# Seven-product (Winograd) output projection for the second attention layer, with PSUM banks and SBUF tags rearranged to make room

A Trainium2 kernel in Tile, reviewed for correctness before it was run.

## The reference

~~~python
import numpy as np
import jax
import jax.numpy as jnp
def _softmax(x, axis=-1):
    return jax.nn.softmax(x, axis=axis)
def _gelu(x):
    return jax.nn.gelu(x, approximate=True)
def _silu(x):
    return jax.nn.silu(x)
def _sigmoid(x):
    return jax.nn.sigmoid(x)
def _layernorm(x, axis=-1, eps=1e-05):
    m = jnp.mean(x, axis=axis, keepdims=True)
    v = jnp.var(x, axis=axis, keepdims=True)
    return (x - m) / jnp.sqrt(v + eps)
def _scatter_add(tgt, idx, src, axis=0):
    return tgt.at[idx].add(src)
def _segment_sum(src, seg, n):
    return jax.ops.segment_sum(src, seg, n)
kernel_name = 'mk_seq_postln_d2_jaxref_r8_2a2c57'
def setup_inputs(seed: int=0):
    np.random.seed(seed)
    _w = jnp.asarray
    def _L0_attn_setup():
        import jax, jax.numpy as jnp
        import numpy as np
        B, S, H = (1, 256, 512)
        NH = 32
        Q_LORA, KV_LORA = (192, 64)
        QK_NOPE, QK_ROPE = (128, 64)
        Q_HEAD = QK_NOPE + QK_ROPE
        V_HEAD = 128
        key = jax.random.key(seed)
        ks = jax.random.split(key, 12)
        def lin(k, out_d, in_d):
            s = 1.0 / np.sqrt(in_d)
            return jax.random.uniform(k, (out_d, in_d), jnp.float32, -s, s)
        return {'hidden_size': jax.random.normal(ks[0], (B, S, H), jnp.float32), 'Wq_c': lin(ks[1], Q_LORA, H), 'bq_c': jnp.zeros((Q_LORA,), jnp.float32), 'Wq_up': lin(ks[2], NH * Q_HEAD, Q_LORA), 'bq_up': jnp.zeros((NH * Q_HEAD,), jnp.float32), 'Wkv_c': lin(ks[3], KV_LORA + QK_ROPE, H), 'bkv_c': jnp.zeros((KV_LORA + QK_ROPE,), jnp.float32), 'Wkv_up': lin(ks[4], NH * (QK_NOPE + V_HEAD), KV_LORA), 'bkv_up': jnp.zeros((NH * (QK_NOPE + V_HEAD),), jnp.float32), 'Wo': lin(ks[5], H, V_HEAD), 'bo': jnp.zeros((H,), jnp.float32)}
    _L0_attn_in = _L0_attn_setup()
    def _L0_ffn_setup():
        import jax, jax.numpy as jnp
        import numpy as np
        B, S, H, I = (4, 256, 512, 1376)
        def _dequant(wq, scale):
            return wq.astype(jnp.float32) * scale[:, None]
        key = jax.random.key(seed)
        ks = jax.random.split(key, 7)
        x = jax.random.normal(ks[0], (B, S, H), dtype=jnp.float32)
        gate_wq = jax.random.randint(ks[1], (I, H), -128, 128, dtype=jnp.int32)
        up_wq = jax.random.randint(ks[2], (I, H), -128, 128, dtype=jnp.int32)
        down_wq = jax.random.randint(ks[3], (H, I), -128, 128, dtype=jnp.int32)
        gate_scale = jax.random.uniform(ks[4], (I,), dtype=jnp.float32) * 0.01 + 0.0001
        up_scale = jax.random.uniform(ks[5], (I,), dtype=jnp.float32) * 0.01 + 0.0001
        down_scale = jax.random.uniform(ks[6], (H,), dtype=jnp.float32) * 0.01 + 0.0001
        return {'x': x, 'gate_wq': gate_wq, 'up_wq': up_wq, 'down_wq': down_wq, 'gate_scale': gate_scale, 'up_scale': up_scale, 'down_scale': down_scale}
    _L0_ffn_in = _L0_ffn_setup()
    def _L1_attn_setup():
        import jax, jax.numpy as jnp
        import numpy as np
        H = 32
        DN = 128
        DR = 64
        DV = 128
        DQ = DN + DR
        HID = 512
        NEG_INF = -1e+30
        key = jax.random.key(seed)
        k0, k1, k2, k3 = jax.random.split(key, 4)
        B, S = (4, 128)
        hidden_states = jax.random.normal(k0, (B, S, HID), dtype=jnp.float32)
        wq = jax.random.normal(k1, (HID, H * DQ), dtype=jnp.float32) * 0.02
        wkv = jax.random.normal(k2, (HID, H * (DN + DV) + DR), dtype=jnp.float32) * 0.02
        wo = jax.random.normal(k3, (H * DV, HID), dtype=jnp.float32) * 0.02
        return {'hidden_states': hidden_states, 'wq': wq, 'wkv': wkv, 'wo': wo}
    _L1_attn_in = _L1_attn_setup()
    def _L1_ffn_setup():
        import jax, jax.numpy as jnp
        import numpy as np
        import math
        E, DK, R = (8, 32, 16)
        SCALING = 16.0 / 16.0
        key = jax.random.key(seed)
        ks = jax.random.split(key, 7)
        Bt, S, Din, Dout = (4, 256, 512, 512)
        x = jax.random.normal(ks[0], (Bt, S, Din), jnp.float32)
        W = jax.random.normal(ks[1], (Dout, Din), jnp.float32) * 0.02
        b = jnp.zeros((Dout,), jnp.float32)
        Wq = jax.random.normal(ks[2], (E * DK, Din), jnp.float32) * 0.02
        Wk = jax.random.normal(ks[3], (E * DK, Din), jnp.float32) * 0.02
        A = jax.random.normal(ks[4], (E, R, Din), jnp.float32) * 0.02
        Bm = jax.random.normal(ks[5], (E, Dout, R), jnp.float32) * 0.02
        return {'x': x, 'W': W, 'b': b, 'Wq': Wq, 'Wk': Wk, 'A': A, 'Bm': Bm}
    _L1_ffn_in = _L1_ffn_setup()
    _d = {'L0_attn_hidden_size': _L0_attn_in['hidden_size'], 'L0_attn_Wq_c': _L0_attn_in['Wq_c'], 'L0_attn_bq_c': _L0_attn_in['bq_c'], 'L0_attn_Wq_up': _L0_attn_in['Wq_up'], 'L0_attn_bq_up': _L0_attn_in['bq_up'], 'L0_attn_Wkv_c': _L0_attn_in['Wkv_c'], 'L0_attn_bkv_c': _L0_attn_in['bkv_c'], 'L0_attn_Wkv_up': _L0_attn_in['Wkv_up'], 'L0_attn_bkv_up': _L0_attn_in['bkv_up'], 'L0_attn_Wo': _L0_attn_in['Wo'], 'L0_attn_bo': _L0_attn_in['bo'], 'L0_ffn_gate_wq': _L0_ffn_in['gate_wq'], 'L0_ffn_up_wq': _L0_ffn_in['up_wq'], 'L0_ffn_down_wq': _L0_ffn_in['down_wq'], 'L0_ffn_gate_scale': _L0_ffn_in['gate_scale'], 'L0_ffn_up_scale': _L0_ffn_in['up_scale'], 'L0_ffn_down_scale': _L0_ffn_in['down_scale'], 'L1_attn_wq': _L1_attn_in['wq'], 'L1_attn_wkv': _L1_attn_in['wkv'], 'L1_attn_wo': _L1_attn_in['wo'], 'L1_ffn_W': _L1_ffn_in['W'], 'L1_ffn_b': _L1_ffn_in['b'], 'L1_ffn_Wq': _L1_ffn_in['Wq'], 'L1_ffn_Wk': _L1_ffn_in['Wk'], 'L1_ffn_A': _L1_ffn_in['A'], 'L1_ffn_Bm': _L1_ffn_in['Bm']}
    _x0 = _d['L0_attn_hidden_size']
    _d['L0_attn_hidden_size'] = jax.random.normal(jax.random.fold_in(jax.random.key(seed), 1), (4, 256, 512), dtype=_x0.dtype)
    del _x0
    return _d
def reference(L0_attn_hidden_size, L0_attn_Wq_c, L0_attn_bq_c, L0_attn_Wq_up, L0_attn_bq_up, L0_attn_Wkv_c, L0_attn_bkv_c, L0_attn_Wkv_up, L0_attn_bkv_up, L0_attn_Wo, L0_attn_bo, L0_ffn_gate_wq, L0_ffn_up_wq, L0_ffn_down_wq, L0_ffn_gate_scale, L0_ffn_up_scale, L0_ffn_down_scale, L1_attn_wq, L1_attn_wkv, L1_attn_wo, L1_ffn_W, L1_ffn_b, L1_ffn_Wq, L1_ffn_Wk, L1_ffn_A, L1_ffn_Bm):
    def _L0_attn_ref(hidden_size, Wq_c, bq_c, Wq_up, bq_up, Wkv_c, bkv_c, Wkv_up, bkv_up, Wo, bo):
        import jax, jax.numpy as jnp
        import numpy as np
        B, S, H = (1, 256, 512)
        NH = 32
        Q_LORA, KV_LORA = (192, 64)
        QK_NOPE, QK_ROPE = (128, 64)
        Q_HEAD = QK_NOPE + QK_ROPE
        V_HEAD = 128
        b, s, _ = hidden_size.shape
        q_c = hidden_size @ Wq_c.T + bq_c
        q = (q_c @ Wq_up.T + bq_up).reshape(b, s, NH, Q_HEAD).transpose(0, 2, 1, 3)
        kv = hidden_size @ Wkv_c.T + bkv_c
        kv_nope, kv_rope = (kv[..., :KV_LORA], kv[..., KV_LORA:])
        kvu = (kv_nope @ Wkv_up.T + bkv_up).reshape(b, s, NH, QK_NOPE + V_HEAD).transpose(0, 2, 1, 3)
        k_nope, v = (kvu[..., :QK_NOPE], kvu[..., QK_NOPE:])
        k_rope = jnp.broadcast_to(kv_rope[:, None, :, :], (b, NH, s, QK_ROPE))
        k = jnp.concatenate([k_nope, k_rope], axis=-1)
        scores = jnp.einsum('bhqd,bhkd->bhqk', q, k) / np.sqrt(Q_HEAD)
        attn = jax.nn.softmax(scores, axis=-1)
        o = jnp.einsum('bhqk,bhkv->bhqv', attn, v)
        out = jnp.einsum('bhsv,Hv->bsH', o, Wo) + bo
        return out
    def _L0_ffn_ref(x, gate_wq, up_wq, down_wq, gate_scale, up_scale, down_scale):
        import jax, jax.numpy as jnp
        import numpy as np
        B, S, H, I = (4, 256, 512, 1376)
        def _dequant(wq, scale):
            return wq.astype(jnp.float32) * scale[:, None]
        gate_w = _dequant(gate_wq, gate_scale)
        up_w = _dequant(up_wq, up_scale)
        down_w = _dequant(down_wq, down_scale)
        gate = jax.nn.silu(jnp.einsum('bsh,ih->bsi', x, gate_w))
        up = jnp.einsum('bsh,ih->bsi', x, up_w)
        intermediate = gate * up
        return jnp.einsum('bsi,hi->bsh', intermediate, down_w)
    def _L1_attn_ref(hidden_states, wq, wkv, wo):
        import jax, jax.numpy as jnp
        import numpy as np
        H = 32
        DN = 128
        DR = 64
        DV = 128
        DQ = DN + DR
        HID = 512
        NEG_INF = -1e+30
        B, S, D = hidden_states.shape
        q = jnp.einsum('bsd,de->bse', hidden_states, wq).reshape(B, S, H, DQ)
        kv = jnp.einsum('bsd,de->bse', hidden_states, wkv)
        k = kv[..., :H * DN].reshape(B, S, H, DN)
        v = kv[..., H * DN:H * (DN + DV)].reshape(B, S, H, DV)
        scale = DQ ** (-0.5)
        scores = jnp.einsum('bqhd,bkhd->bhqk', q[..., :DN], k) * scale
        causal = jnp.tril(jnp.ones((S, S), dtype=bool))
        scores = jnp.where(causal[None, None], scores, NEG_INF)
        probs = jax.nn.softmax(scores, axis=-1)
        attn = jnp.einsum('bhqk,bkhd->bqhd', probs, v).reshape(B, S, H * DV)
        return jnp.einsum('bse,ed->bsd', attn, wo)
    def _L1_ffn_ref(x, W, b, Wq, Wk, A, Bm):
        import jax, jax.numpy as jnp
        import numpy as np
        import math
        E, DK, R = (8, 32, 16)
        SCALING = 16.0 / 16.0
        Bt, S, Din = x.shape
        result = jnp.einsum('bsi,oi->bso', x, W) + b
        q = jnp.einsum('bsi,ni->bsn', x, Wq).reshape(Bt, S, E, DK)
        k = jnp.einsum('bsi,ni->bsn', x, Wk).reshape(Bt, S, E, DK)
        scores = jnp.einsum('bsed,bsed->bse', q, k) / math.sqrt(DK)
        w = jax.nn.softmax(scores, axis=-1)
        h = jnp.einsum('bsi,eri->bser', x, A)
        combined = jnp.einsum('bse,bser,eor->bso', w, h, Bm) * SCALING
        return result + combined
    x = L0_attn_hidden_size
    x = _layernorm(x + _L0_attn_ref(x, L0_attn_Wq_c, L0_attn_bq_c, L0_attn_Wq_up, L0_attn_bq_up, L0_attn_Wkv_c, L0_attn_bkv_c, L0_attn_Wkv_up, L0_attn_bkv_up, L0_attn_Wo, L0_attn_bo), axis=-1)
    x = _layernorm(x + _L0_ffn_ref(x, L0_ffn_gate_wq, L0_ffn_up_wq, L0_ffn_down_wq, L0_ffn_gate_scale, L0_ffn_up_scale, L0_ffn_down_scale), axis=-1)
    x = _layernorm(x + _L1_attn_ref(x, L1_attn_wq, L1_attn_wkv, L1_attn_wo), axis=-1)
    x = _layernorm(x + _L1_ffn_ref(x, L1_ffn_W, L1_ffn_b, L1_ffn_Wq, L1_ffn_Wk, L1_ffn_A, L1_ffn_Bm), axis=-1)
    return x
_drawn_inputs = setup_inputs
def setup_inputs(seed=0):
    import zlib
    import numpy as np
    out = dict(_drawn_inputs(seed))
    spreads = {'L0_attn_bq_c': (0.0, 0.8),
     'L0_attn_bq_up': (0.0, 0.8),
     'L0_attn_bkv_c': (0.0, 0.1),
     'L0_attn_bkv_up': (0.0, 0.1),
     'L0_attn_bo': (0.0, 0.1),
     'L1_ffn_b': (0.0, 0.1)}
    factors = {'L1_attn_wq': 4.038,
     'L1_ffn_Wq': 8.0,
     'L1_ffn_Wk': 8.0,
     'L1_ffn_A': 4.771,
     'L1_ffn_Bm': 4.776}
    for name, (base, spread) in spreads.items():
        noise = np.random.default_rng([zlib.crc32(name.encode()), seed]).standard_normal(out[name].shape)
        drawn = base * np.exp(spread * noise) if base else spread * noise
        out[name] = jnp.asarray(drawn.astype(out[name].dtype))
    for name, factor in factors.items():
        out[name] = (out[name] * factor).astype(out[name].dtype)
    return out
~~~

## The kernel before

This version passed the check below.

~~~python
import math
from contextlib import ExitStack, contextmanager
import concourse.bass as bass
import concourse.tile as tile
from concourse import mybir
from concourse._compat import with_exitstack
from concourse.masks import make_identity
F32 = mybir.dt.float32
I32 = mybir.dt.int32
AF = mybir.ActivationFunctionType
ALU = mybir.AluOpType
AX = mybir.AxisListType
PSUM = bass.MemoryType.PSUM
P = 128
B, S, D = 4, 256, 512
N = B * S
NT = N // P
DC = D // P
NH = 32
GH = 4
NG = NH // GH
DN, DR, DV = 128, 64, 128
RQ, RKV = 192, 64
RQ2 = RQ // 2
I = 1376
IW = [min(P, I - c) for c in range(0, I, P)]
NI = len(IW)
E, DK, R = 8, 32, 16
EPS = 1e-5
NEG = -1e30
QSCALE = 1.0 / math.sqrt(DN + DR)
@with_exitstack
def tile_decoder2(ctx: ExitStack, tc: tile.TileContext, a: dict, out: bass.AP):
    nc = tc.nc
    const = ctx.enter_context(tc.tile_pool(name="const", bufs=1))
    small = ctx.enter_context(tc.tile_pool(name="small", bufs=4))
    ps = {}
    @contextmanager
    def banks(name, **bufs):
        with tc.tile_pool(name=name, bufs=1, space=PSUM) as pool:
            ps["pool"], ps["bufs"] = pool, bufs
            yield
    def bank(tag, shape=(P, 512)):
        return ps["pool"].tile(list(shape), F32, tag=tag, name=f"ps_{tag}", bufs=ps["bufs"][tag])
    def wload(tag, shape, src):
        t = wts.tile(shape, F32, tag=tag, name=f"w_{tag}")
        nc.sync.dma_start(out=t, in_=src)
        return t
    def mm(o, pairs):
        for i, (l, r) in enumerate(pairs):
            nc.tensor.matmul(o, l, r, start=(i == 0), stop=(i == len(pairs) - 1))
    ident = const.tile([P, P], F32, name="ident")
    make_identity(nc, ident)
    mask = const.tile([P, 2, P], F32, name="mask")
    nc.gpsimd.memset(mask, 0.0)
    nc.gpsimd.affine_select(
        out=mask, in_=mask, pattern=[[0, 2], [-1, P]], compare_op=ALU.is_ge,
        fill=NEG, base=0, channel_multiplier=1,
    )
    x = const.tile([P, NT, D], F32, name="x")
    xT = const.tile([P, DC, N], F32, name="xT")
    fb = const.tile([P, D], F32, name="fb")
    gsc = const.tile([P, NI], F32, name="gsc")
    usc = const.tile([P, NI], F32, name="usc")
    def layernorm(t, transposed=True):
        xt = x[:, t, :]
        st = small.tile([P, 6], F32, name="st")
        nc.vector.bn_stats(st, xt)
        mv = small.tile([P, 2], F32, name="mv")
        nc.vector.bn_aggr(mv, st)
        ve = small.tile([P, 1], F32, name="ve")
        nc.vector.tensor_scalar(ve, mv[:, 1:2], EPS, None, ALU.add)
        sd = small.tile([P, 1], F32, name="sd")
        nc.scalar.activation(sd, ve, AF.Sqrt)
        rs = small.tile([P, 1], F32, name="rs")
        nc.vector.reciprocal(rs, sd)
        nc.vector.tensor_scalar(xt, xt, mv[:, 0:1], rs, ALU.subtract, ALU.mult)
        if transposed:
            tp = bank("t", (P, DC, P))
            for d in range(DC):
                nc.tensor.transpose(tp[:, d, :], x[:, t, d * P:(d + 1) * P], ident)
            nc.vector.tensor_copy(xT[:, :, t * P:(t + 1) * P], tp)
    NP = NH // 2
    FP = 4
    LW = DR + RKV + 1
    ps0 = ExitStack()
    ps0.enter_context(banks("ps0", p=2, s=2, t=2, o=2))
    with tc.tile_pool(name="l0", bufs=1) as l0, tc.tile_pool(name="l0b", bufs=2) as l0b:
        wkn = l0.tile([P, NH, RKV + 1], F32, name="wkn")
        nc.sync.dma_start(out=wkn, in_=a["wkn"])
        wm = l0.tile([RQ2 + 1, 2, NH, LW], F32, name="wm")
        def load_qn(g):
            t = l0b.tile([P, GH, RQ + 1], F32, tag="wqn", name="wqn", bufs=3)
            nc.sync.dma_start(out=t, in_=a["wqn"][:, g * GH:(g + 1) * GH, :])
            return t
        wqc = l0.tile([P, DC, RQ], F32, name="wqc")
        wkvc = l0.tile([P, DC, DR + RKV], F32, name="wkvc")
        cb = l0.tile([P, 3], F32, name="cb")
        wvl = l0.tile([P, NP, DV], F32, name="wvl")
        bv = l0.tile([P, NH], F32, name="bv")
        wo0 = l0.tile([P, D], F32, name="wo0")
        for g in range(NG):
            wqn = load_qn(g)
            if g == 1:
                nc.sync.dma_start(out=wqc, in_=a["wqc"])
                nc.sync.dma_start(out=wkvc, in_=a["wkvc"])
                nc.sync.dma_start(out=cb[:RQ2, 0:2], in_=a["bqc"])
                nc.sync.dma_start(out=cb[:, 2:3], in_=a["bkvc"])
            if g >= 4:
                nc.sync.dma_start(out=xT[:, g - 4, :], in_=a["xT"][:, g - 4, :])
            heads = slice(g * GH, (g + 1) * GH)
            for m in range(2):
                rows_m = RQ2 + m
                pj = bank("p", (P, GH, RKV + 1))
                for hh in range(GH):
                    mm(pj[:rows_m, hh, :], [
                        (wqn[:, hh, m * RQ2:m * RQ2 + rows_m], wkn[:, g * GH + hh, :])
                    ])
                if m == 0:
                    nc.scalar.copy(wm[:rows_m, m, heads, DR:], pj[:rows_m])
                else:
                    nc.vector.tensor_copy(wm[:rows_m, m, heads, DR:], pj[:rows_m])
        nc.sync.dma_start(out=wm[:RQ2, 0, :, :DR], in_=a["wqr0"])
        nc.sync.dma_start(out=wm[:, 1, :, :DR], in_=a["wqr1"])
        nc.sync.dma_start(out=bv, in_=a["bv"])
        nc.sync.dma_start(out=wvl, in_=a["wvl"])
        nc.sync.dma_start(out=x, in_=a["x"])
        bo = l0.tile([P, D], F32, name="bo")
        nc.sync.dma_start(out=bo, in_=a["rows"][:, 0, :])
        nc.sync.dma_start(out=fb, in_=a["rows"][:, 2, :])
        nc.sync.dma_start(out=wo0, in_=a["wo0"])
        nc.sync.dma_start(out=gsc, in_=a["gsc"])
        nc.sync.dma_start(out=usc, in_=a["usc"])
        qcT = l0.tile([RQ2 + 1, 2, N], F32, name="qcT")
        kT = l0.tile([P, N], F32, name="kT")
        cN = l0.tile([P, NT, RKV], F32, name="cN")
        nc.vector.memset(qcT[RQ2:RQ2 + 1, 1, :], 1.0)
        for hf in range(2):
            cols = bass.ts(hf, 512)
            for m in range(2):
                pj = bank("p")
                mm(pj[:RQ2], [(wqc[:, c, m * RQ2:(m + 1) * RQ2], xT[:, c, cols]) for c in range(DC)])
                nc.vector.tensor_scalar(qcT[:RQ2, m, cols], pj[:RQ2], cb[:RQ2, m:m + 1], None, ALU.add)
            pj = bank("p")
            mm(pj, [(wkvc[:, c, :], xT[:, c, cols]) for c in range(DC)])
            nc.vector.tensor_scalar(kT[:, cols], pj, cb[:, 2:3], None, ALU.add)
        qh = {}
        def q_unit(h, hf):
            if h not in qh:
                qh[h] = l0b.tile([P, N], F32, tag=f"qh{h % 2}", name=f"qh{h}")
            cols = bass.ts(hf, 512)
            pj = bank("p")
            mm(pj, [
                (wm[:RQ2, 0, h, :P], qcT[:RQ2, 0, cols]),
                (wm[:, 1, h, :P], qcT[:, 1, cols]),
            ])
            nc.scalar.activation(qh[h][:, cols], pj, AF.Copy, scale=QSCALE)
        for u in [(h, hf) for h in range(2) for hf in range(2)]:
            q_unit(*u)
        beta = l0.tile([P, NT, NH], F32, name="beta")
        for t in range(NT):
            toks = bass.ts(t, P)
            pj = bank("p", (P, NH))
            mm(pj, [
                (qcT[:RQ2, 0, toks], wm[:RQ2, 0, :, P]),
                (qcT[:, 1, toks], wm[:, 1, :, P]),
            ])
            nc.scalar.activation(beta[:, t, :], pj, AF.Copy, scale=QSCALE)
        for t in range(NT):
            tp = bank("t", (P, P))
            nc.tensor.transpose(tp, kT[:, bass.ts(t, P)], ident)
            nc.vector.tensor_copy(cN[:, t, :], tp[:, DR:])
        for t in range(NT):
            nc.gpsimd.tensor_tensor(x[:, t, :], x[:, t, :], bo, ALU.add)
        bvs = l0.tile([P, 1], F32, name="bvs")
        nc.vector.tensor_reduce(bvs, bv, AX.X, ALU.add)
        oacc = l0.tile([P, N], F32, name="oacc")
        def scores0(j, b):
            keys = bass.ts(b, S)
            scs = []
            for h in (2 * j, 2 * j + 1):
                sc = bank("s", (P, 2, S))
                for qt in range(2):
                    mm(sc[:, qt, :], [(qh[h][:, bass.ts(2 * b + qt, P)], kT[:, keys])])
                scs.append(sc)
            nmx = small.tile([P, 2, 2], F32, name="nmx")
            for i, sc in enumerate(scs):
                nc.vector.tensor_reduce(nmx[:, i, :], sc, AX.X, ALU.max, negate=True)
            be = beta[:, 2 * b:2 * b + 2, 2 * j:2 * j + 2].rearrange("p t h -> p h t")
            nmb = small.tile([P, 2, 2], F32, name="nmb")
            nc.vector.tensor_tensor(nmb, nmx, be, ALU.subtract)
            bias = small.tile([P, 2, 2], F32, name="ebias")
            nc.vector.tensor_tensor(bias, nmb, be, ALU.add)
            pr = l0b.tile([P, 2, 2, S], F32, tag="pr", name="pr")
            sm = small.tile([P, 2, 2], F32, name="sm")
            for i, sc in enumerate(scs):
                for qt in range(2):
                    nc.scalar.activation(
                        pr[:, i, qt, :], sc[:, qt, :], AF.Exp, bias=bias[:, i, qt:qt + 1],
                        accum_out=sm[:, i, qt:qt + 1],
                    )
            return pr, sm
        def softmax0(pr, sm):
            rc = small.tile([P, 2, 2], F32, name="rc")
            for i in range(2):
                nc.vector.reciprocal(rc[:, i, :], sm[:, i, :])
                for qt in range(2):
                    nc.vector.tensor_scalar(
                        pr[:, i, qt, :], pr[:, i, qt, :], rc[:, i, qt:qt + 1], None, ALU.mult
                    )
            return pr
        def transposes0(pr):
            pTs = []
            for i in range(2):
                tp = bank("t", (P, 2, S))
                for kt in range(2):
                    for qt in range(2):
                        nc.tensor.transpose(
                            tp[:, kt, qt * P:(qt + 1) * P], pr[:, i, qt, kt * P:(kt + 1) * P], ident
                        )
                pT = l0b.tile([P, 2, S], F32, tag=f"pT{i}", name=f"pT{i}")
                nc.vector.tensor_copy(pT, tp)
                pTs.append(pT)
            return pTs
        pc = {}
        def output0(j, b, pTs):
            if j not in pc:
                pc[j] = l0b.tile([P, N], F32, tag="pc", name=f"pc{j}", bufs=2 * FP)
            po = bank("o", (P, S))
            for kt in range(2):
                for i in range(2):
                    nc.tensor.matmul(
                        po[i * RKV:(i + 1) * RKV, :], cN[:, 2 * b + kt, :], pTs[i][:, kt, :],
                        start=(kt == 0), stop=(kt == 1),
                    )
            nc.scalar.copy(pc[j][:, bass.ts(b, S)], po)
        def value_unit(j0, hf):
            cols = bass.ts(hf, 512)
            pj = bank("p")
            mm(pj, [(wvl[:, j, :], pc[j][:, cols]) for j in range(j0, j0 + FP)])
            if j0 == 0:
                nc.vector.tensor_scalar(oacc[:, cols], pj, bvs, None, ALU.add)
            else:
                nc.vector.tensor_tensor(oacc[:, cols], pj, oacc[:, cols], ALU.add)
        pending, flush = None, []
        for j in range(NP):
            todo = [(h, hf) for h in (2 * j + 2, 2 * j + 3) for hf in range(2)] if j + 1 < NP else []
            for b in range(B):
                pr, sm = scores0(j, b)
                if pending:
                    pTs = transposes0(pending[2])
                if todo:
                    q_unit(*todo.pop(0))
                if flush and b >= 2:
                    value_unit(*flush.pop(0))
                if pending:
                    output0(pending[0], pending[1], pTs)
                pending = (j, b, softmax0(pr, sm))
            if j % FP == FP - 1:
                flush += [(j + 1 - FP, hf) for hf in range(2)]
        output0(pending[0], pending[1], transposes0(pending[2]))
        for u in flush:
            value_unit(*u)
        for t in range(NT):
            pj = bank("p")
            mm(pj, [(oacc[:, t * P:(t + 1) * P], wo0)])
            nc.vector.tensor_tensor(x[:, t, :], pj, x[:, t, :], ALU.add)
            layernorm(t)
    wts = ctx.enter_context(tc.tile_pool(name="wts", bufs=2))
    def load_pair(tag, name, j):
        g, c0 = j // 2, (j % 2) * 2 * DN
        return wload(tag, [P, DC, 2 * DN], a[name][g, :, :, c0:c0 + 2 * DN])
    def load_v(g):
        t = wts.tile([P, DC, GH * DV], F32, tag="wc", name="w_wc", bufs=1)
        nc.sync.dma_start(out=t, in_=a["wv1"][g])
        return t
    with tc.tile_pool(name="f0", bufs=1) as f0, tc.tile_pool(name="f0b", bufs=2) as f0b:
        dsc = f0.tile([P, D], F32, name="dsc")
        nc.sync.dma_start(out=dsc, in_=a["rows"][:, 1, :])
        wd = f0.tile([P, NI, D], F32, name="wd")
        hT = [f0.tile([P, N], F32, tag=f"hT{c}", name=f"hT{c}") for c in range(NI)]
        def load_int(dst, src, w, name, shape):
            wi = f0b.tile(shape, I32, tag="wi" + name, name="wi" + name)
            nc.sync.dma_start(out=wi[:w], in_=src)
            nc.gpsimd.tensor_copy(dst, wi[:w])
        def load_gu(c):
            w, got = IW[c], []
            for name in ("wg", "wu"):
                wf = f0b.tile([P, DC, w], F32, tag=name, name=name)
                src = a[name][:, c * DC * P:c * DC * P + DC * w].rearrange("p (d i) -> p d i", d=DC)
                load_int(wf, src, P, name, [P, DC, w])
                got.append(wf)
            return got
        ahead = load_gu(0)
        for c, w in enumerate(IW):
            wg, wu = ahead
            if c + 1 < NI:
                ahead = load_gu(c + 1)
            load_int(wd[:w, c, :], a["wd"][c * P:c * P + w, :], w, "wd", [P, D])
            for hf in range(2):
                cols = bass.ts(hf, 512)
                pg = bank("p")
                mm(pg[:w], [(wg[:, d, :], xT[:, d, cols]) for d in range(DC)])
                pu = bank("s")
                mm(pu[:w], [(wu[:, d, :], xT[:, d, cols]) for d in range(DC)])
                sg = f0b.tile([P, 512], F32, name="sg")
                nc.scalar.activation(sg[:w], pg[:w], AF.Silu, scale=gsc[:w, c:c + 1])
                nc.vector.scalar_tensor_tensor(
                    hT[c][:w, cols], pu[:w], usc[:w, c:c + 1], sg[:w], ALU.mult, ALU.mult
                )
        wq, wk, wv, wo = {0: load_pair("wa", "wq1", 0)}, {0: load_pair("wb", "wk1", 0)}, {0: load_v(0)}, {}
        for t in range(NT):
            po = bank("o")
            mm(po, [(hT[c][:w, t * P:(t + 1) * P], wd[:w, c, :]) for c, w in enumerate(IW)])
            y = f0b.tile([P, D], F32, name="y")
            nc.vector.tensor_tensor(y, po, dsc, ALU.mult)
            nc.gpsimd.tensor_tensor(x[:, t, :], x[:, t, :], y, ALU.add)
            layernorm(t)
    ps0.close()
    HN = N // 2
    with banks("ps1", b0=1, b1=1, b2=1, q=1, s=2, t=1, o=1), \
            tc.tile_pool(name="l1", bufs=2) as l1, tc.tile_pool(name="l1x", bufs=1) as l1x:
        qn, kn, v, att = {}, {}, {}, {}
        def xblock(k, m):
            return xT[:, 2 * k:2 * k + 2, m * HN:(m + 1) * HN]
        def xcomb(name, l, r):
            t = l1x.tile([P, 2, HN], F32, name=name)
            nc.vector.tensor_tensor(t, l, r, ALU.subtract)
            return t
        t3 = xcomb("t3", xblock(1, 1), xblock(0, 1))
        t1 = xblock(0, 1)
        nc.vector.tensor_tensor(t1, t1, xblock(0, 0), ALU.subtract)
        t2 = xcomb("t2", xblock(1, 1), t1)
        t4 = xcomb("t4", xblock(1, 0), t2)
        right = (xblock(0, 0), t2, xblock(1, 0), t3, t1, t4, xblock(1, 1))
        def left(w, n, tag, bufs):
            l11, l12 = w[:, 0:2, 0:n], w[:, 2:4, 0:n]
            l21, l22 = w[:, 0:2, n:2 * n], w[:, 2:4, n:2 * n]
            c = l1.tile([P, 4, 2, n], F32, tag=tag, name=f"c_{tag}", bufs=bufs)
            s1, s2, s3, s4 = (c[:, i] for i in range(4))
            nc.gpsimd.tensor_tensor(s1, l21, l22, ALU.add)
            nc.gpsimd.tensor_tensor(s2, s1, l11, ALU.subtract)
            nc.gpsimd.tensor_tensor(s3, l11, l21, ALU.subtract)
            nc.gpsimd.tensor_tensor(s4, l12, s2, ALU.subtract)
            return (l11, s2, l12, s3, s1, l22, s4)
        def seven(multiply, shape, dst, scale=1.0):
            st = {}
            def tmp(name):
                t = l1.tile([P, *shape], F32, tag=name, name=name)
                st[name] = t
                return t
            def product(i, tag, first):
                if first:
                    st[tag] = bank(tag, (P, *shape))
                multiply(i, st[tag], first)
                return st[tag]
            def plus(out, acc, other):
                nc.vector.scalar_tensor_tensor(out, acc, scale, st[other], ALU.mult, ALU.add)
            return [
                lambda: nc.scalar.activation(tmp("p1"), product(0, "b0", True), AF.Copy, scale=scale),
                lambda: plus(tmp("u2"), product(1, "b1", True), "p1"),
                lambda: nc.scalar.activation(dst(0, 0), product(2, "b0", False), AF.Copy, scale=scale),
                lambda: plus(tmp("u3"), product(3, "b1", False), "p1"),
                lambda: plus(dst(1, 1), product(4, "b2", True), "u3"),
                lambda: plus(dst(1, 0), product(5, "b1", False), "p1"),
                lambda: plus(dst(0, 1), product(6, "b2", False), "u2"),
            ]
        def qk_units(j):
            if j >= NP:
                return []
            units = []
            for w, tag, store, scale in ((wq, "cq", qn, QSCALE), (wk, "ck", kn, 1.0)):
                lhs = left(w[j], DN, tag, 1)
                for n in range(2):
                    store[2 * j + n] = l1.tile([P, N], F32, tag=f"{tag}o{n}", name=f"{tag}{2 * j + n}")
                def multiply(i, acc, first, lhs=lhs):
                    for k in range(2):
                        nc.tensor.matmul(
                            acc, lhs[i][:, k, :], right[i][:, k, :],
                            start=first and k == 0, stop=k == 1, skip_group_check=True,
                        )
                def dst(n, m, store=store):
                    return store[2 * j + n][:, m * HN:(m + 1) * HN]
                units += seven(multiply, (HN,), dst, scale)
            return units
        def v_units(g):
            if g >= NG:
                return []
            n = 2 * DV
            lhs = left(wv[g], n, "cv", 1)
            v[g] = l1.tile([P, NT, GH * DV], F32, tag="v", name=f"v{g}")
            units = []
            for t0 in (0, 2):
                def multiply(i, acc, first, t0=t0):
                    for tt in range(2):
                        for k in range(2):
                            nc.tensor.matmul(
                                acc[:, tt, :], right[i][:, k, (t0 + tt) * P:(t0 + tt + 1) * P],
                                lhs[i][:, k, :], start=first and tt == 0 and k == 0,
                                stop=k == 1, skip_group_check=True,
                            )
                def dst(nn, m, t0=t0):
                    return v[g][:, 4 * m + t0:4 * m + t0 + 2, nn * n:(nn + 1) * n]
                units += seven(multiply, (2, n), dst)
            return units
        def o_unit(j, t):
            pj = bank("q")
            mm(pj, [(att[j][:, i, t * P:(t + 1) * P], wo[j][:, i, :]) for i in range(2)])
            nc.vector.tensor_tensor(x[:, t, :], pj, x[:, t, :], ALU.add)
        def scores1(h, b):
            sc = bank("s", (P, 3, P))
            q0, q1 = bass.ts(2 * b, P), bass.ts(2 * b + 1, P)
            mm(sc[:, 0, :], [(qn[h][:, q0], kn[h][:, q0])])
            mm(sc[:, 1:3, :], [(qn[h][:, q1], kn[h][:, b * S:(b + 1) * S])])
            diag = sc[:, 0:3:2, :]
            nc.vector.tensor_tensor(diag, diag, mask, ALU.add)
            nmx = small.tile([P, 2], F32, name="nmx")
            parts = (slice(0, 1), slice(1, 3))
            for qt, pt in enumerate(parts):
                nc.vector.tensor_reduce(nmx[:, qt:qt + 1], sc[:, pt, :], AX.XY, ALU.max, negate=True)
            pr = l1.tile([P, 3, P], F32, tag="pr", name="pr", bufs=3)
            sm = small.tile([P, 2], F32, name="sm")
            for qt, pt in enumerate(parts):
                nc.scalar.activation(
                    pr[:, pt, :], sc[:, pt, :], AF.Exp, bias=nmx[:, qt:qt + 1],
                    accum_out=sm[:, qt:qt + 1],
                )
            return pr, sm
        def softmax1(pr, sm):
            rc = small.tile([P, 2], F32, name="rc")
            nc.vector.reciprocal(rc, sm)
            for qt, pt in enumerate((slice(0, 1), slice(1, 3))):
                nc.vector.tensor_scalar(pr[:, pt, :], pr[:, pt, :], rc[:, qt:qt + 1], None, ALU.mult)
            return pr
        def transposes1(pr):
            tp = bank("t", (P, 3, P))
            for i in range(3):
                nc.tensor.transpose(tp[:, i, :], pr[:, i, :], ident)
            pT = l1.tile([P, 3, P], F32, tag="pT", name="pT")
            nc.vector.tensor_copy(pT, tp)
            return pT
        def output1(h, b, pT):
            j, (g, hh) = h // 2, divmod(h, GH)
            if j not in att:
                att[j] = l1.tile([P, 2, N], F32, tag="att", name=f"att{j}")
            hv = slice(hh * DV, (hh + 1) * DV)
            po = bank("o", (P, S))
            nc.tensor.matmul(po, v[g][:, 2 * b, hv], pT[:, 0:2, :], start=True, stop=False)
            nc.tensor.matmul(po[:, P:], v[g][:, 2 * b + 1, hv], pT[:, 2, :], start=False, stop=True)
            nc.scalar.copy(att[j][:, h % 2, b * S:(b + 1) * S], po)
        def merged(*lists):
            keyed = [((i + 0.5) / len(us), n, u) for n, us in enumerate(lists) for i, u in enumerate(us)]
            return [u for _, _, u in sorted(keyed, key=lambda e: e[:2])]
        for u in qk_units(0) + v_units(0):
            u()
        pending, v_todo = None, []
        for j in range(NP):
            if j + 1 < NP:
                wq[j + 1], wk[j + 1] = load_pair("wa", "wq1", j + 1), load_pair("wb", "wk1", j + 1)
            wo[j] = wload("wd", [P, 2, D], a["wo1"][j // 2, :, 2 * (j % 2):2 * (j % 2) + 2, :])
            if j % 2 == 0:
                if j // 2 + 1 < NG:
                    wv[j // 2 + 1] = load_v(j // 2 + 1)
                v_todo = v_units(j // 2 + 1)
            nv = len(v_todo) if j % 2 else len(v_todo) // 2
            o_todo = [lambda t=t: o_unit(j - 1, t) for t in range(NT)] if j else []
            todo = merged(qk_units(j + 1) + v_todo[:nv], o_todo)
            v_todo = v_todo[nv:]
            for i in range(2 * B):
                h, b = 2 * j + i // B, i % B
                now = todo[len(todo) * i // (2 * B):len(todo) * (i + 1) // (2 * B)]
                pr, sm = scores1(h, b)
                for u in now[:len(now) // 2]:
                    u()
                if pending:
                    pT = transposes1(pending[2])
                for u in now[len(now) // 2:]:
                    u()
                if pending:
                    output1(pending[0], pending[1], pT)
                pending = (h, b, softmax1(pr, sm))
        output1(pending[0], pending[1], transposes1(pending[2]))
        wf = wts.tile([P, DC, D], F32, tag="wc", name="wf", bufs=1)
        nc.sync.dma_start(out=wf, in_=a["wf"])
        wqk = wts.tile([P, DC, 2 * E * DK], F32, tag="we", name="wqk", bufs=1)
        nc.sync.dma_start(out=wqk, in_=a["wqk"])
        wA = wload("wa", [P, DC, E * R], a["wA"])
        wB = wload("wd", [P, D], a["wB"])
        for t in range(NT):
            o_unit(NP - 1, t)
            layernorm(t)
    with banks("ps2", p=2, s=2, t=2, o=2), tc.tile_pool(name="f1", bufs=2) as f1:
        iscale = 1.0 / math.sqrt(DK)
        for t in range(NT):
            cols = bass.ts(t, P)
            xts = [xT[:, d, cols] for d in range(DC)]
            pqk = bank("p", (P, 2, E * DK))
            mm(pqk, [(xts[d], wqk[:, d, :]) for d in range(DC)])
            qs = f1.tile([P, E * DK], F32, name="qs")
            nc.scalar.copy(qs, pqk[:, 0, :])
            qk = f1.tile([P, E, DK], F32, name="qk")
            nc.vector.tensor_tensor(qk.rearrange("p e d -> p (e d)"), pqk[:, 1, :], qs, ALU.mult)
            se = small.tile([P, E], F32, name="se")
            nc.vector.tensor_reduce(se, qk, AX.X, ALU.add)
            nmx = small.tile([P, 1], F32, name="nmx1")
            nc.vector.tensor_reduce(nmx, se, AX.X, ALU.max, negate=True)
            nms = small.tile([P, 1], F32, name="nms")
            nc.vector.tensor_scalar(nms, nmx, iscale, None, ALU.mult)
            we = small.tile([P, E], F32, name="we")
            sm = small.tile([P, 1], F32, name="sm1")
            nc.scalar.activation(we, se, AF.Exp, bias=nms, scale=iscale, accum_out=sm)
            rc = small.tile([P, 1], F32, name="rc1")
            nc.vector.reciprocal(rc, sm)
            wn = small.tile([P, E], F32, name="wn")
            nc.vector.tensor_scalar(wn, we, rc, None, ALU.mult)
            ph = bank("s", (P, E, R))
            mm(ph, [(xts[d], wA[:, d, :]) for d in range(DC)])
            hw = f1.tile([P, E, R], F32, name="hw")
            nc.vector.tensor_tensor(hw, ph, wn.unsqueeze(2).to_broadcast([P, E, R]), ALU.mult)
            tp = bank("t", (P, P))
            nc.tensor.transpose(tp, hw.rearrange("p e r -> p (e r)"), ident)
            hwT = f1.tile([P, P], F32, name="hwT")
            nc.vector.tensor_copy(hwT, tp)
            po = bank("o")
            mm(po, [(xts[d], wf[:, d, :]) for d in range(DC)] + [(hwT, wB)])
            nc.gpsimd.tensor_tensor(x[:, t, :], x[:, t, :], fb, ALU.add)
            nc.vector.tensor_tensor(x[:, t, :], po, x[:, t, :], ALU.add)
            layernorm(t, transposed=False)
            nc.sync.dma_start(out=out[t * P:(t + 1) * P, :], in_=x[:, t, :])
def _layouts(i):
    import numpy as np
    def chunks(w):
        return w.reshape(-1, P, w.shape[1]).transpose(1, 0, 2)
    def groups(w):
        return w.reshape(DC, P, NG, GH * DN).transpose(2, 1, 0, 3)
    def int_chunks(w):
        wt = chunks(w.T)
        return np.concatenate([wt[:, :, c * P:c * P + n].reshape(P, -1) for c, n in enumerate(IW)], axis=1)
    def columns(s):
        full = np.zeros((NI * P,), s.dtype)
        full[:I] = s
        return full.reshape(NI, P).T
    i = {k: np.asarray(v) for k, v in i.items()}
    x = i["L0_attn_hidden_size"].reshape(N, D)
    kvc = i["L0_attn_Wkv_c"]
    bkvc = i["L0_attn_bkv_c"]
    q = np.concatenate([i["L0_attn_Wq_up"], i["L0_attn_bq_up"][:, None]], axis=1)
    q = q.reshape(NH, DN + DR, RQ + 1)
    qr = q[:, DN:].transpose(2, 0, 1)
    kv = np.concatenate([i["L0_attn_Wkv_up"], i["L0_attn_bkv_up"][:, None]], axis=1)
    kv = kv.reshape(NH, DN + DV, RKV + 1)
    wkv = i["L1_attn_wkv"]
    o = {
        "x": x.reshape(NT, P, D).transpose(1, 0, 2),
        "xT": chunks(x.T),
        "wqc": chunks(i["L0_attn_Wq_c"].T),
        "bqc": i["L0_attn_bq_c"].reshape(2, RQ2).T,
        "wkvc": chunks(np.concatenate([kvc[RKV:], kvc[:RKV]], axis=0).T),
        "bkvc": np.concatenate([bkvc[RKV:], bkvc[:RKV]])[:, None],
        "wqn": q[:, :DN].transpose(1, 0, 2),
        "wqr0": qr[:RQ2],
        "wqr1": qr[RQ2:],
        "wkn": kv[:, :DN].transpose(1, 0, 2),
        "wvl": kv[:, DN:, :RKV].reshape(NH // 2, 2, DV, RKV).transpose(1, 3, 0, 2).reshape(P, NH // 2, DV),
        "bv": kv[:, DN:, RKV].T,
        "wo0": i["L0_attn_Wo"].T,
        "rows": np.broadcast_to(
            np.stack([i["L0_attn_bo"], i["L0_ffn_down_scale"], i["L1_ffn_b"]]), (P, 3, D)
        ),
        "wg": int_chunks(i["L0_ffn_gate_wq"]),
        "wu": int_chunks(i["L0_ffn_up_wq"]),
        "wd": i["L0_ffn_down_wq"].T,
        "gsc": columns(i["L0_ffn_gate_scale"]),
        "usc": columns(i["L0_ffn_up_scale"]),
        "wq1": groups(i["L1_attn_wq"].reshape(D, NH, DN + DR)[:, :, :DN]),
        "wk1": groups(wkv[:, :NH * DN]),
        "wv1": groups(wkv[:, NH * DN:NH * (DN + DV)]),
        "wo1": i["L1_attn_wo"].reshape(NG, GH, DV, D).transpose(0, 2, 1, 3),
        "wf": chunks(i["L1_ffn_W"].T),
        "wqk": chunks(np.concatenate([i["L1_ffn_Wq"], i["L1_ffn_Wk"]], axis=0).T),
        "wA": chunks(i["L1_ffn_A"].reshape(E * R, D).T),
        "wB": i["L1_ffn_Bm"].transpose(0, 2, 1).reshape(E * R, D),
    }
    return {k: np.ascontiguousarray(v) for k, v in o.items()}
def kernel(**inputs):
    import concourse.bacc as bacc
    from concourse.bass_utils import run_bass_kernel_spmd
    nc = bacc.Bacc("TRN2", target_bir_lowering=False, num_devices=1)
    arrays, args = {}, {}
    for name, v in _layouts(inputs).items():
        arrays[f"in_{name}"] = v
        args[name] = nc.dram_tensor(
            f"in_{name}", v.shape, mybir.dt.from_np(v.dtype), kind="ExternalInput"
        ).ap()
    out = nc.dram_tensor("out_0", (N, D), F32, kind="ExternalOutput").ap()
    with tile.TileContext(nc) as tc:
        tile_decoder2(tc, args, out)
    r = run_bass_kernel_spmd(nc, [arrays], core_ids=[0])
    return r.results[0]["out_0"].reshape(B, S, D)
~~~

## The change

The layer-1 output projection for a head pair becomes one 2x2 block product with seven multiplications instead of eight. The blocks are two token halves by two heads of `att[j]`, and two heads by two column halves of `wo[j]`. GpSimd forms the operand sums, PSUM chains build the partial results, and each result is added straight into `x`. The `q` bank goes to a second transpose bank. `fb`, `wqk` and the temporaries move or shrink so that the new `co` and `ct` tiles fit.

~~~diff
--- before.py
+++ after.py
@@ -58,9 +58,8 @@
         fill=NEG, base=0, channel_multiplier=1,
     )
     x = const.tile([P, NT, D], F32, name="x")
     xT = const.tile([P, DC, N], F32, name="xT")
-    fb = const.tile([P, D], F32, name="fb")
     gsc = const.tile([P, NI], F32, name="gsc")
     usc = const.tile([P, NI], F32, name="usc")
     def layernorm(t, transposed=True):
         xt = x[:, t, :]
@@ -126,9 +125,8 @@
         nc.sync.dma_start(out=wvl, in_=a["wvl"])
         nc.sync.dma_start(out=x, in_=a["x"])
         bo = l0.tile([P, D], F32, name="bo")
         nc.sync.dma_start(out=bo, in_=a["rows"][:, 0, :])
-        nc.sync.dma_start(out=fb, in_=a["rows"][:, 2, :])
         nc.sync.dma_start(out=wo0, in_=a["wo0"])
         nc.sync.dma_start(out=gsc, in_=a["gsc"])
         nc.sync.dma_start(out=usc, in_=a["usc"])
         qcT = l0.tile([RQ2 + 1, 2, N], F32, name="qcT")
@@ -317,9 +315,9 @@
             nc.gpsimd.tensor_tensor(x[:, t, :], x[:, t, :], y, ALU.add)
             layernorm(t)
     ps0.close()
     HN = N // 2
-    with banks("ps1", b0=1, b1=1, b2=1, q=1, s=2, t=1, o=1), \
+    with banks("ps1", b0=1, b1=1, b2=1, s=2, t=2, o=1), \
             tc.tile_pool(name="l1", bufs=2) as l1, tc.tile_pool(name="l1x", bufs=1) as l1x:
         qn, kn, v, att = {}, {}, {}, {}
         def xblock(k, m):
             return xT[:, 2 * k:2 * k + 2, m * HN:(m + 1) * HN]
@@ -345,9 +343,9 @@
             return (l11, s2, l12, s3, s1, l22, s4)
         def seven(multiply, shape, dst, scale=1.0):
             st = {}
             def tmp(name):
-                t = l1.tile([P, *shape], F32, tag=name, name=name)
+                t = l1.tile([P, *shape], F32, tag=name, name=name, bufs=1)
                 st[name] = t
                 return t
             def product(i, tag, first):
                 if first:
@@ -402,10 +400,62 @@
                 def dst(nn, m, t0=t0):
                     return v[g][:, 4 * m + t0:4 * m + t0 + 2, nn * n:(nn + 1) * n]
                 units += seven(multiply, (2, n), dst)
             return units
+        def o_units(j):
+            if j < 0:
+                return []
+            n = D // 2
+            l11, l12, l21, l22 = (att[j][:, k, m * HN:(m + 1) * HN] for m in range(2) for k in range(2))
+            r11, r12, r21, r22 = (wo[j][:, k, m * n:(m + 1) * n] for k in range(2) for m in range(2))
+            sc = l1.tile([P, 4, HN], F32, tag="co", name="co", bufs=1)
+            s1, s2, s3, s4 = (sc[:, i] for i in range(4))
+            nc.gpsimd.tensor_tensor(s1, l21, l22, ALU.add)
+            nc.gpsimd.tensor_tensor(s2, s1, l11, ALU.subtract)
+            nc.gpsimd.tensor_tensor(s3, l11, l21, ALU.subtract)
+            nc.gpsimd.tensor_tensor(s4, l12, s2, ALU.subtract)
+            tc4 = l1.tile([P, 4, n], F32, tag="ct", name="ct", bufs=1)
+            u1, u2, u3, u4 = (tc4[:, i] for i in range(4))
+            nc.gpsimd.tensor_tensor(u1, r12, r11, ALU.subtract)
+            nc.gpsimd.tensor_tensor(u2, r22, u1, ALU.subtract)
+            nc.gpsimd.tensor_tensor(u3, r22, r12, ALU.subtract)
+            nc.gpsimd.tensor_tensor(u4, r21, u2, ALU.subtract)
+            lhs = (l11, s2, l12, s3, s1, l22, s4)
+            rhs = (r11, u2, r21, u3, u1, u4, r22)
+            units = []
+            for t0 in (0, 2):
+                st = {}
+                xb = [[x[:, 4 * m + t0:4 * m + t0 + 2, k * n:(k + 1) * n] for k in range(2)] for m in range(2)]
+                def product(i, tag, first, t0=t0, st=st):
+                    if first:
+                        st[tag] = bank(tag, (P, 2, n))
+                    for tt in range(2):
+                        nc.tensor.matmul(
+                            st[tag][:, tt, :], lhs[i][:, (t0 + tt) * P:(t0 + tt + 1) * P], rhs[i],
+                            start=first and tt == 0, stop=True, skip_group_check=True,
+                        )
+                    return st[tag]
+                def plus(m, k, *args, xb=xb, product=product):
+                    acc = product(*args)
+                    nc.vector.tensor_tensor(xb[m][k], acc, xb[m][k], ALU.add)
+                def first(xb=xb, product=product):
+                    p1 = l1.tile([P, 2, n], F32, tag="p1", name="p1", bufs=1)
+                    nc.scalar.copy(p1, product(0, "b0", True))
+                    for m, k in ((0, 1), (1, 1), (1, 0)):
+                        nc.gpsimd.tensor_tensor(xb[m][k], xb[m][k], p1, ALU.add)
+                steps = [
+                    first,
+                    lambda plus=plus: plus(0, 1, 1, "b1", True),
+                    lambda plus=plus: plus(0, 0, 2, "b0", False),
+                    lambda plus=plus: plus(1, 1, 3, "b1", False),
+                    lambda plus=plus: plus(1, 1, 4, "b2", True),
+                    lambda plus=plus: plus(1, 0, 5, "b1", False),
+                    lambda plus=plus: plus(0, 1, 6, "b2", False),
+                ]
+                units += steps
+            return [lambda u=units[i:i + 2]: [f() for f in u] for i in range(0, len(units), 2)]
         def o_unit(j, t):
-            pj = bank("q")
+            pj = bank(f"b{t % 3}")
             mm(pj, [(att[j][:, i, t * P:(t + 1) * P], wo[j][:, i, :]) for i in range(2)])
             nc.vector.tensor_tensor(x[:, t, :], pj, x[:, t, :], ALU.add)
         def scores1(h, b):
             sc = bank("s", (P, 3, P))
@@ -447,11 +497,8 @@
             po = bank("o", (P, S))
             nc.tensor.matmul(po, v[g][:, 2 * b, hv], pT[:, 0:2, :], start=True, stop=False)
             nc.tensor.matmul(po[:, P:], v[g][:, 2 * b + 1, hv], pT[:, 2, :], start=False, stop=True)
             nc.scalar.copy(att[j][:, h % 2, b * S:(b + 1) * S], po)
-        def merged(*lists):
-            keyed = [((i + 0.5) / len(us), n, u) for n, us in enumerate(lists) for i, u in enumerate(us)]
-            return [u for _, _, u in sorted(keyed, key=lambda e: e[:2])]
         for u in qk_units(0) + v_units(0):
             u()
         pending, v_todo = None, []
         for j in range(NP):
@@ -462,10 +509,10 @@
                 if j // 2 + 1 < NG:
                     wv[j // 2 + 1] = load_v(j // 2 + 1)
                 v_todo = v_units(j // 2 + 1)
             nv = len(v_todo) if j % 2 else len(v_todo) // 2
-            o_todo = [lambda t=t: o_unit(j - 1, t) for t in range(NT)] if j else []
-            todo = merged(qk_units(j + 1) + v_todo[:nv], o_todo)
+            q_todo = qk_units(j + 1)
+            todo = q_todo[:7] + o_units(j - 1) + q_todo[7:] + v_todo[:nv]
             v_todo = v_todo[nv:]
             for i in range(2 * B):
                 h, b = 2 * j + i // B, i % B
                 now = todo[len(todo) * i // (2 * B):len(todo) * (i + 1) // (2 * B)]
@@ -481,12 +528,12 @@
                 pending = (h, b, softmax1(pr, sm))
         output1(pending[0], pending[1], transposes1(pending[2]))
         wf = wts.tile([P, DC, D], F32, tag="wc", name="wf", bufs=1)
         nc.sync.dma_start(out=wf, in_=a["wf"])
-        wqk = wts.tile([P, DC, 2 * E * DK], F32, tag="we", name="wqk", bufs=1)
-        nc.sync.dma_start(out=wqk, in_=a["wqk"])
+        wqk = [wload("wb", [P, 2, 2 * E * DK], a["wqk"][:, 2 * k:2 * k + 2, :]) for k in range(2)]
         wA = wload("wa", [P, DC, E * R], a["wA"])
         wB = wload("wd", [P, D], a["wB"])
+        fb = wload("wd", [P, D], a["rows"][:, 2, :])
         for t in range(NT):
             o_unit(NP - 1, t)
             layernorm(t)
     with banks("ps2", p=2, s=2, t=2, o=2), tc.tile_pool(name="f1", bufs=2) as f1:
@@ -494,9 +541,9 @@
         for t in range(NT):
             cols = bass.ts(t, P)
             xts = [xT[:, d, cols] for d in range(DC)]
             pqk = bank("p", (P, 2, E * DK))
-            mm(pqk, [(xts[d], wqk[:, d, :]) for d in range(DC)])
+            mm(pqk, [(xts[d], wqk[d // 2][:, d % 2, :]) for d in range(DC)])
             qs = f1.tile([P, E * DK], F32, name="qs")
             nc.scalar.copy(qs, pqk[:, 0, :])
             qk = f1.tile([P, E, DK], F32, name="qk")
             nc.vector.tensor_tensor(qk.rearrange("p e d -> p (e d)"), pqk[:, 1, :], qs, ALU.mult)
~~~

## The check

The check is the build for the chip, then a run in the instruction-level simulator with its race detector on. The run must end, and the outputs must be finite and agree with the reference within bounds. The ways it can end:

A. it passes
B. a data race: two accesses to the same memory (SBUF, PSUM or DRAM) that nothing orders, a PSUM bank conflict among them
C. a semaphore race: a wait that different increments can meet, or an increment or clear that is not ordered with a wait and can change what the wait sees
D. deadlock or hang: instructions wait on each other for ever, whether the build finds the cycle, the simulator stops, or the run times out
E. NaN or inf turns up in an output or on the way
F. wrong values: finite, but they differ from the reference by more than the check allows
G. a read of memory that was never written or still holds another tile's data, or an access out of bounds
H. the build refuses the kernel: no space, an operand or instruction that the hardware rules do not allow, or a check of the builder such as low-precision accumulation
I. the chip stops the program with an error

## The review, before the run

**Order of `att` writes and reads (greatest risk).** `output1` runs one step late. At `i = 7` of trip `j-1`, `pending` becomes `(2j-1, 3, ...)`. That output is issued only inside `i = 0` of trip `j`, after both halves of `now`.

The old `o_unit` calls were lambdas run inside the `i` loop. They came in token order, so tiles 6 and 7 were reached after that output.

The new `o_units(j - 1)` is called while `todo` is being built, before the `i` loop. Its multiplications are deferred, but its GpSimd sums are issued at once: `nc.gpsimd.tensor_tensor(s1, l21, l22, ALU.add)`. Here `l22` is `att[j-1][:, 1, 512:1024]`.

The pending call is for `h = 2j-1`, `b = 3`, so `h % 2 = 1`. It writes `att[j-1][:, 1, 768:1024]`, the last 256 columns of `l22`. In program order the read of these columns precedes their only write.

Dependency tracking follows program order, so it makes the ScalarE copy wait for the GpSimd read (write after read). That is not a race. The read is ordered, but on the wrong side of the write.

The first case is `j = 1` with `att[0]`. The tile already has its slot from earlier outputs, but these columns hold whatever was there before. By my count `att` starts about 160 KiB into the partition, not counting the 16 KiB scratch, where layer 0's `pc` tiles probably lived. The simulator should refuse bytes that still belong to an earlier tile. If the bytes were never written, it should refuse them too. `s2` and `s4` inherit the fault. No later line recomputes them.

**Algebra: sound.** Products 0 to 6 are P1=l11·r11, P6=s2·u2, P2=l12·r21, P7=s3·u3, P5=s1·u1, P4=l22·u4 and P3=s4·r22. The four results are:
- x00 gets P1+P2.
- x01 gets P1+P6+(P5+P3).
- x11 gets P1+(P6+P7)+P5.
- x10 gets P1+(P6+P7+P4).

With `u4 = r21 - u2` every sign is right. The block indices in both generator expressions match, and `xb` matches `(t0 + tt) * P` within each half.

**PSUM flags: sound.** `start=first and tt == 0` clears the whole bank's written bits, as the Trainium skill, PSUM — Partial Sum Buffer, states. The `tt = 1` matmul therefore overwrites, and later products accumulate. `v_units` already used this pattern.

**PSUM banks: sound.** 3 + 2 + 2 + 1 = 8. Each group of seven finishes before the next opens: `q_todo[:7]`, then the 14 steps, then `q_todo[7:]`, then whole groups of seven from `v_todo`. No chain is cut by a single-slot `b0`, `b1` or `b2`. `o_unit` takes these banks only after the loop.

**Closures: sound.** `t0`, `st`, `xb`, `product` and `plus` are bound by defaults. `lhs` and `rhs` are set once per call.

**SBUF space: sound.** `co` and `ct` add 8 + 4 KiB. Removing `we` saves 8, `fb` saves 2 and single-slot `p1`, `u2`, `u3` save 6. The net is 4 KiB less than the version that built.

**Slots: sound.** `wqk` takes both `wb` slots after the last `wk` use. `wB` and `fb` take the `wd` slots. `fb` must wait for `wo[15]`, whose last readers are the closing `o_unit` calls. Those calls do not need `fb`, so there is no cycle. `co` and `p1` with one slot only serialise. `att` with two slots covers trips `j-1` and `j`.

**Engines and numerics: sound.** GpSimd touches SBUF only, and VectorE takes one PSUM input. Winograd in fp32 costs little accuracy and is already used for q, k and v.

**Least trust:** the eager `s1` sum over `l22` in `o_units`.

A 3%, B 1%, C 1%, D 2%, E 8%, F 6%, G 77%, H 2%, I 0%

Forecast: G

## The result

The version read memory that it had not written, or went out of bounds.

~~~text
RuntimeError: Attempt to read data for sbuf tensor att0_4737 (id: 822) accessed memory that's potentially conflicting with
  - pc13_3092 (line 226, id: 506)
~~~

## The repair

A later version passed the same check. Against the failing version:

~~~diff
--- before.py
+++ after.py
@@ -403,25 +403,27 @@
             return units
         def o_units(j):
             if j < 0:
-                return []
-            n = D // 2
-            l11, l12, l21, l22 = (att[j][:, k, m * HN:(m + 1) * HN] for m in range(2) for k in range(2))
-            r11, r12, r21, r22 = (wo[j][:, k, m * n:(m + 1) * n] for k in range(2) for m in range(2))
-            sc = l1.tile([P, 4, HN], F32, tag="co", name="co", bufs=1)
-            s1, s2, s3, s4 = (sc[:, i] for i in range(4))
-            nc.gpsimd.tensor_tensor(s1, l21, l22, ALU.add)
-            nc.gpsimd.tensor_tensor(s2, s1, l11, ALU.subtract)
-            nc.gpsimd.tensor_tensor(s3, l11, l21, ALU.subtract)
-            nc.gpsimd.tensor_tensor(s4, l12, s2, ALU.subtract)
-            tc4 = l1.tile([P, 4, n], F32, tag="ct", name="ct", bufs=1)
-            u1, u2, u3, u4 = (tc4[:, i] for i in range(4))
-            nc.gpsimd.tensor_tensor(u1, r12, r11, ALU.subtract)
-            nc.gpsimd.tensor_tensor(u2, r22, u1, ALU.subtract)
-            nc.gpsimd.tensor_tensor(u3, r22, r12, ALU.subtract)
-            nc.gpsimd.tensor_tensor(u4, r21, u2, ALU.subtract)
-            lhs = (l11, s2, l12, s3, s1, l22, s4)
-            rhs = (r11, u2, r21, u3, u1, u4, r22)
-            units = []
+                return None, []
+            n, lhs, rhs, units = D // 2, [], [], []
+            def combine():
+                l11, l12, l21, l22 = (
+                    att[j][:, k, m * HN:(m + 1) * HN] for m in range(2) for k in range(2)
+                )
+                r11, r12, r21, r22 = (wo[j][:, k, m * n:(m + 1) * n] for k in range(2) for m in range(2))
+                sc = l1.tile([P, 4, HN], F32, tag="co", name="co", bufs=1)
+                s1, s2, s3, s4 = (sc[:, i] for i in range(4))
+                nc.gpsimd.tensor_tensor(s1, l21, l22, ALU.add)
+                nc.gpsimd.tensor_tensor(s2, s1, l11, ALU.subtract)
+                nc.gpsimd.tensor_tensor(s3, l11, l21, ALU.subtract)
+                nc.gpsimd.tensor_tensor(s4, l12, s2, ALU.subtract)
+                tc4 = l1.tile([P, 4, n], F32, tag="ct", name="ct", bufs=1)
+                u1, u2, u3, u4 = (tc4[:, i] for i in range(4))
+                nc.gpsimd.tensor_tensor(u1, r12, r11, ALU.subtract)
+                nc.gpsimd.tensor_tensor(u2, r22, u1, ALU.subtract)
+                nc.gpsimd.tensor_tensor(u3, r22, r12, ALU.subtract)
+                nc.gpsimd.tensor_tensor(u4, r21, u2, ALU.subtract)
+                lhs.extend((l11, s2, l12, s3, s1, l22, s4))
+                rhs.extend((r11, u2, r21, u3, u1, u4, r22))
             for t0 in (0, 2):
                 st = {}
                 xb = [[x[:, 4 * m + t0:4 * m + t0 + 2, k * n:(k + 1) * n] for k in range(2)] for m in range(2)]
@@ -452,7 +454,7 @@
                     lambda plus=plus: plus(0, 1, 6, "b2", False),
                 ]
                 units += steps
-            return [lambda u=units[i:i + 2]: [f() for f in u] for i in range(0, len(units), 2)]
+            return combine, [lambda u=units[i:i + 2]: [f() for f in u] for i in range(0, len(units), 2)]
         def o_unit(j, t):
             pj = bank(f"b{t % 3}")
             mm(pj, [(att[j][:, i, t * P:(t + 1) * P], wo[j][:, i, :]) for i in range(2)])
@@ -511,10 +513,13 @@
                 v_todo = v_units(j // 2 + 1)
             nv = len(v_todo) if j % 2 else len(v_todo) // 2
             q_todo = qk_units(j + 1)
-            todo = q_todo[:7] + o_units(j - 1) + q_todo[7:] + v_todo[:nv]
+            combine, o_todo = o_units(j - 1)
+            todo = q_todo[:7] + o_todo + q_todo[7:] + v_todo[:nv]
             v_todo = v_todo[nv:]
             for i in range(2 * B):
                 h, b = 2 * j + i // B, i % B
+                if i == 1 and combine:
+                    combine()
                 now = todo[len(todo) * i // (2 * B):len(todo) * (i + 1) // (2 * B)]
                 pr, sm = scores1(h, b)
                 for u in now[:len(now) // 2]:
~~~

## Which parts matter

Each of these was run through the same check:

- only the part of the repair at lines 514 to 514 (from `todo = q_todo[:7] + o_units(j - 1) + q_todo[7:] + v_todo[:nv]`) of the failing version: was refused by the build ("ValueError: not enough values to unpack (expected 2, got 0) /   line 645, in kernel: tile_decoder2(tc, args, out) /   line 514, in tile_decoder2: combine, o_todo = o_units(j - 1)")
- the repair without its part at lines 406 to 424 (from `return []`) of the failing version: was refused by the build ("ValueError: not enough values to unpack (expected 2, got 0) /   line 647, in kernel: tile_decoder2(tc, args, out) /   line 514, in tile_decoder2: combine, o_todo = o_units(j - 1)")
- the repair without its part at lines 455 to 455 (from `return [lambda u=units[i:i + 2]: [f() for f in u] for i in range(0, le`) of the failing version: was refused by the build ("ValueError: too many values to unpack (expected 2) /   line 649, in kernel: tile_decoder2(tc, args, out) /   line 516, in tile_decoder2: combine, o_todo = o_units(j - 1)")
- the repair without its part at lines 518 to 518 (from `now = todo[len(todo) * i // (2 * B):len(todo) * (i + 1) // (2 * B)]`) of the failing version: was refused by the build ("IndexError: list index out of range /   line 524, in tile_decoder2: u() /   line 457, in <lambda>: return combine, [lambda u=units[i:i + 2]: [f() for f in u] for i in range(0, len(units), 2)]")

## Why

**The fault.** `o_units(j - 1)` is called while `todo` is being built: `todo = q_todo[:7] + o_units(j - 1) + q_todo[7:] + v_todo[:nv]`. That line stands before the `i` loop of trip `j`. The matmuls inside `o_units` are deferred in lambdas, but the GpSimd sums that form its operands are issued during the call. The first of them is `nc.gpsimd.tensor_tensor(s1, l21, l22, ALU.add)`.

The attention output runs one step late. In trip `j = 0`, step `i = 0` has nothing pending. Steps 1 to 7 issue `output1` for heads and batches (0,0), (0,1), (0,2), (0,3), (1,0), (1,1) and (1,2). The output for head 1, batch 3 is still pending when trip 0 ends, and it is issued inside `i = 0` of trip 1.

That output is the only writer of `att[0][:, 1, 768:1024]`, through `nc.scalar.copy(att[j][:, h % 2, b * S:(b + 1) * S], po)`. The generator runs `m` outside and `k` inside, so `l22` is `att[0][:, 1, 512:1024]`. The eager sum therefore reads 256 columns before their only write.

Tracking follows program order, so the late copy waits for the read. Nothing is unordered, and this is not a race. `att0` already has its slot from the earlier outputs. Those 256 columns still carry bytes of a layer-0 tile, and the tool names it: `pc13_3092`.

The sum `s1` is the only early reader of these columns. `l22` itself is used in product 5, which is deferred. In trip 1 `todo` has 14 + 7 + 7 = 28 units, and the first projection unit falls in `i = 2`, after the pending output.

**The repair.** The sums move into `combine()`, which is called under `if i == 1 and combine:`. By then `i = 0` has issued the pending output, so every column of `att[j-1]` has been written. `combine()` also stands before the first unit that needs it. In trips 1 to 13 that unit falls in `i = 2`. In trip 14 `todo` has 21 units and it falls in `i = 3`. In trip 15 `todo` has 7 units and it falls in `i = 1`, after the call. The read now follows the write, so this cures the fault and does not merely silence the check.

`lhs` and `rhs` become lists filled by `extend`, because the lambdas are created before the operands exist. The pair `return None, []` and `return combine, [...]` carries the new function out.

**The runs of parts.** The first three stopped on the size of the unpacked value, so they show only that the return form and the call site must change together. The run without the call of `combine()` stopped with "list index out of range", because `lhs` was still empty. None of the four built a kernel, so none separates the cure from its plumbing. That separation rests on the code.

The four `u` sums over `wo[j]` moved too. Their operand was loaded a trip earlier, so they had no part in the fault. Leaving them eager was not run.

**Not settled.** The tool names the tensor and its earlier owner, but not the reading instruction or the columns. The run ended at its first report, so the same early read in trips 2 to 15 follows from the code only.

## On a chip

It would do harm: the sum would take whatever bytes lie there, and from trip 3 on these are values of `att[j-3]` in the same slot. With finite stale bytes the error cancels, apart from rounding, in the block `xb[0][1]` and stays in `xb[1][0]` and `xb[1][1]`, which spoils the rows of batch 3 without an error. This rests on the code's algebra; it was not run on a chip, and whether the size would exceed the check's bounds is not shown.

## The review in hindsight

The review was right in letter and in cause. The deciding step was to separate what `o_units` defers from what it issues at once: "Its multiplications are deferred, but its GpSimd sums are issued at once". It then followed `pending` across the end of a trip and found that columns 768 to 1024 of the second head were written only in `i = 0` of the next trip.

It also placed the read before the write in program order, which ruled out a race and led to G. Its guess that layer 0's `pc` tiles had lived there was confirmed by `pc13_3092`.

One small weakness: "By my count `att` starts about 160 KiB into the partition" is given without its sum, and the tool prints no address. The finding of the early read does not rest on that number; it bears on whether the read is refused as another tile's bytes or as never written.

The parts it closed as sound stayed closed. The algebra, banks and slot counts are unchanged in the version that passed; of the closures, only `lhs` and `rhs` differ, which are now filled later by `combine()`.

## What to carry to other kernels

When work is moved into a function that returns deferred units, list which instructions are issued in the call itself and which run later. In a loop whose last output is left pending for the next trip, any read of that output's tile issued before it finds the tile only partly written. Automatic ordering does not help, because it keeps a read that stands before its write in the code exactly there. Replacing per-tile reads with block sums widens each read, so the latest write to the whole block must be checked again.
